# Expert phase: double-buffered queue rows, a separate index buffer for the add-back, and gathers issued ahead of adds on the Pool queue

A Trainium2 kernel in raw Bass, reviewed for correctness before it was run.

## The reference

~~~python
import numpy as np
import jax
import jax.numpy as jnp
def _softmax(x, axis=-1):
    return jax.nn.softmax(x, axis=axis)
def _gelu(x):
    return jax.nn.gelu(x, approximate=True)
def _silu(x):
    return jax.nn.silu(x)
def _sigmoid(x):
    return jax.nn.sigmoid(x)
def _layernorm(x, axis=-1, eps=1e-05):
    m = jnp.mean(x, axis=axis, keepdims=True)
    v = jnp.var(x, axis=axis, keepdims=True)
    return (x - m) / jnp.sqrt(v + eps)
def _scatter_add(tgt, idx, src, axis=0):
    return tgt.at[idx].add(src)
def _segment_sum(src, seg, n):
    return jax.ops.segment_sum(src, seg, n)
kernel_name = 'mk_gnn_ffn_d1_gnn_r32_d0d9a0'
def setup_inputs(seed: int=0):
    np.random.seed(seed)
    _w = jnp.asarray
    def _rec_inputs():
        import jax
        import jax.numpy as jnp
        _gk = jax.random.key(seed)
        x = -0.0003713 + 1 * jax.random.normal(jax.random.fold_in(_gk, 1), (3125, 256), jnp.float32)
        _s = jax.random.randint(jax.random.fold_in(_gk, 2), (25000,), 0, 3125, jnp.int32)
        _d = jax.random.randint(jax.random.fold_in(_gk, 3), (25000,), 0, 3125, jnp.int32)
        _loop = jnp.arange(3125, dtype=jnp.int32)
        src = jnp.concatenate([_s, _d, _loop])
        dst = jnp.concatenate([_d, _s, _loop])
        _o = jnp.argsort(dst, stable=True)
        src = src[_o]
        dst = dst[_o]
        edge_weight1 = 0.000937891 + 0.999965 * jax.random.normal(jax.random.fold_in(_gk, 12), (53125, 1), jnp.float32)
        return (x, src, dst, edge_weight1)
    x, src, dst, edge_weight1 = _rec_inputs()
    def _L0_gnn_setup():
        import jax, jax.numpy as jnp
        import numpy as np
        N_NODES = 50000
        N_EDGES = 25000
        D_IN = 256
        D_OUT = 256
        key = jax.random.key(seed)
        ks = jax.random.split(key, 8)
        feat = jax.random.normal(ks[0], (N_NODES, D_IN), dtype=jnp.float32)
        weight = jax.random.normal(ks[1], (N_EDGES, 1), dtype=jnp.float32)
        src = jax.random.randint(ks[2], (N_EDGES,), 0, N_NODES, dtype=jnp.int32)
        dst = jax.random.randint(ks[3], (N_EDGES,), 0, N_NODES, dtype=jnp.int32)
        W_pool = jax.random.normal(ks[4], (D_IN, D_IN), dtype=jnp.float32) * 0.05
        b_pool = jnp.zeros((D_IN,), dtype=jnp.float32)
        W_self = jax.random.normal(ks[5], (D_OUT, D_IN), dtype=jnp.float32) * 0.05
        b_self = jnp.zeros((D_OUT,), dtype=jnp.float32)
        W_neigh = jax.random.normal(ks[6], (D_OUT, D_IN), dtype=jnp.float32) * 0.05
        b_neigh = jnp.zeros((D_OUT,), dtype=jnp.float32)
        return {'feat': feat, 'weight': weight, 'src': src, 'dst': dst, 'W_pool': W_pool, 'b_pool': b_pool, 'W_self': W_self, 'b_self': b_self, 'W_neigh': W_neigh, 'b_neigh': b_neigh}
    _L0_gnn_all = _L0_gnn_setup()
    _L0_gnn_in = {k: v for k, v in _L0_gnn_all.items() if k in ('W_pool', 'b_pool', 'W_self', 'b_self', 'W_neigh', 'b_neigh')}
    del _L0_gnn_all
    def _L0_ffn_setup():
        import jax, jax.numpy as jnp
        import numpy as np
        TOP_K = 2
        key = jax.random.key(seed)
        ks = jax.random.split(key, 4)
        B, L, D, H, E = (8, 128, 256, 1024, 8)
        s = 0.02
        return {'x': jax.random.normal(ks[0], (B, L, D), jnp.float32), 'Wg': jax.random.normal(ks[1], (D, E), jnp.float32) * s, 'bg': jnp.zeros((E,), jnp.float32), 'W1': jax.random.normal(ks[2], (E, D, H), jnp.float32) * s, 'b1': jnp.zeros((E, H), jnp.float32), 'W2': jax.random.normal(ks[3], (E, H, D), jnp.float32) * s, 'b2': jnp.zeros((E, D), jnp.float32)}
    _L0_ffn_all = _L0_ffn_setup()
    _L0_ffn_in = {k: v for k, v in _L0_ffn_all.items() if k in ('Wg', 'bg', 'W1', 'b1', 'W2', 'b2')}
    del _L0_ffn_all
    return {'x': x, 'src': src, 'dst': dst, 'edge_weight1': edge_weight1, 'L0_gnn_W_pool': _L0_gnn_in['W_pool'], 'L0_gnn_b_pool': _L0_gnn_in['b_pool'], 'L0_gnn_W_self': _L0_gnn_in['W_self'], 'L0_gnn_b_self': _L0_gnn_in['b_self'], 'L0_gnn_W_neigh': _L0_gnn_in['W_neigh'], 'L0_gnn_b_neigh': _L0_gnn_in['b_neigh'], 'L0_ffn_Wg': _L0_ffn_in['Wg'], 'L0_ffn_bg': _L0_ffn_in['bg'], 'L0_ffn_W1': _L0_ffn_in['W1'], 'L0_ffn_b1': _L0_ffn_in['b1'], 'L0_ffn_W2': _L0_ffn_in['W2'], 'L0_ffn_b2': _L0_ffn_in['b2']}
def reference(x, src, dst, edge_weight1, L0_gnn_W_pool, L0_gnn_b_pool, L0_gnn_W_self, L0_gnn_b_self, L0_gnn_W_neigh, L0_gnn_b_neigh, L0_ffn_Wg, L0_ffn_bg, L0_ffn_W1, L0_ffn_b1, L0_ffn_W2, L0_ffn_b2):
    import jax
    import jax.numpy as jnp
    def _L0_gnn_ref(feat, weight, src, dst, W_pool, b_pool, W_self, b_self, W_neigh, b_neigh):
        import jax, jax.numpy as jnp
        import numpy as np
        N_NODES = 50000
        N_EDGES = 25000
        D_IN = 256
        D_OUT = 256
        n = feat.shape[0]
        h = jax.nn.relu(feat @ W_pool.T + b_pool)
        m = h[src] * weight
        neigh = jax.ops.segment_max(m, dst, num_segments=n)
        deg = jax.ops.segment_sum(jnp.ones((src.shape[0],), feat.dtype), dst, num_segments=n)
        neigh = jnp.where((deg > 0)[:, None], neigh, jnp.zeros((), feat.dtype))
        return feat @ W_self.T + b_self + (neigh @ W_neigh.T + b_neigh)
    def _L0_ffn_ref(x, Wg, bg, W1, b1, W2, b2):
        import jax, jax.numpy as jnp
        import numpy as np
        TOP_K = 2
        B, L, D = x.shape
        E = W1.shape[0]
        xf = x.reshape(-1, D)
        gate_logits = xf @ Wg + bg
        top_w, top_i = jax.lax.top_k(gate_logits, TOP_K)
        top_w = jax.nn.softmax(top_w, axis=-1)
        w_dense = jnp.sum(jax.nn.one_hot(top_i, E, dtype=xf.dtype) * top_w[..., None], axis=1)
        out = jnp.zeros_like(xf)
        for e in range(E):
            h = jax.nn.gelu(xf @ W1[e] + b1[e], approximate=False)
            out = out + w_dense[:, e:e + 1] * (h @ W2[e] + b2[e])
        return out.reshape(B, L, D)
    x = x + _L0_gnn_ref(_layernorm(x, axis=-1), edge_weight1, src, dst, L0_gnn_W_pool, L0_gnn_b_pool, L0_gnn_W_self, L0_gnn_b_self, L0_gnn_W_neigh, L0_gnn_b_neigh)
    x = x + _L0_ffn_ref(_layernorm(x, axis=-1)[None], L0_ffn_Wg, L0_ffn_bg, L0_ffn_W1, L0_ffn_b1, L0_ffn_W2, L0_ffn_b2)[0]
    return x
_drawn_inputs = setup_inputs
def setup_inputs(seed=0):
    import zlib
    import numpy as np
    out = dict(_drawn_inputs(seed))
    spreads = {'L0_gnn_b_pool': (0.0, 0.1),
     'L0_gnn_b_self': (0.0, 0.1),
     'L0_gnn_b_neigh': (0.0, 0.1),
     'L0_ffn_bg': (0.0, 0.272),
     'L0_ffn_b1': (0.0, 0.527),
     'L0_ffn_b2': (0.0, 0.1)}
    factors = {}
    for name, (base, spread) in spreads.items():
        noise = np.random.default_rng([zlib.crc32(name.encode()), seed]).standard_normal(out[name].shape)
        drawn = base * np.exp(spread * noise) if base else spread * noise
        out[name] = jnp.asarray(drawn.astype(out[name].dtype))
    for name, factor in factors.items():
        out[name] = (out[name] * factor).astype(out[name].dtype)
    return out
~~~

## The kernel before

This version passed the check below.

Parts that the change does not touch are left out, as marked.

~~~python
import concourse.bass as bass
from concourse import mybir
from contextlib import ExitStack
F32 = mybir.dt.float32
BF16 = mybir.dt.bfloat16
F16 = mybir.dt.float16
I32 = mybir.dt.int32
U32 = mybir.dt.uint32
ALU = mybir.AluOpType
ACT = mybir.ActivationFunctionType
AX = mybir.AxisListType
P = 128
N, D = 3125, 256
KD = D // P
NT = -(-N // P)
TAIL = N - (NT - 1) * P
E = 53125
COLS = 416
ETAIL = E - (P - 1) * COLS
G = 16
GROUPS = COLS // G
NEXP, HID = 8, 1024
KH = HID // P
CAP = NT * P
MOE_TILES = (2 * N + NEXP * (P - 1)) // P
TABLE = (NEXP * NT + MOE_TILES) * P
CH = 5
XSCALE = 1024.0
TOP = 13
EPS = 1e-5
NEG = -3.0e38
NOWHERE = 1.0e6
PAD_DST = 8191
PIECES = 8
RING = 4
TURNS = MOE_TILES // RING
CREDIT = 2
def gnn_moe(nc, x, src, dst, ew, Wp, bp, Ws, bs, Wn, bn, Wg, bg, W1, b1, W2, b2, out):
    ctx = ExitStack()
    with ctx:
        def sb(name, shape, dt=F32):
            return ctx.enter_context(nc.sbuf_tensor(name, shape, dt))
        def sem(name):
            return ctx.enter_context(nc.semaphore(name))
        def sems(name, n):
            return [sem(f"{name}{i}") for i in range(n)]
        h_dram = nc.dram_tensor("h_rows", (NT * P, D), F32).ap()
        run_dram = nc.dram_tensor("running_max", (P * COLS, D), F32).ap()
        x2_dram = nc.dram_tensor("ffn_in", (NT * P, D), F32).ap()
        w2_split = nc.dram_tensor("w2_parts", (NEXP, P, 2 * KH * D), F16).ap()
        table = nc.dram_tensor("queues", (TABLE, 2), F32).ap()
# ... lines 52 to 54 left out
        ARENA = W2_AT + NEXP * KH * D
        arena = sb("arena", [P, ARENA])
        at = [B1_AT]
        def carve(shape, dt=F32):
            n = 1
            for s in shape:
# ... lines 61 to 93 left out
        WCH = KD * HID
# ... lines 95 to 111 left out
        LATE = 2
# ... lines 113 to 184 left out
        ps = ctx.enter_context(nc.psum_tensor("ps", [P, 8, 512], F32))
# ... lines 186 to 201 left out
        def linker(eng, base=None, s=s_dv, count=dv):
            def link(ins):
                count[0] += 1
                ins.then_inc(s, 1)
                eng.wait_ge(s, count[0] if base is None else base + count[0])
            return link
        s_past = sem("waits_passed")
        def settle(eng):
            eng.sem_inc(s_past, 1)
        def turns(eng, count):
            yield 0
            with eng.Fori(1, count) as it:
                yield it
        CHUNK = NT // 5
# ... lines 216 to 218 left out
        TABLE_W = TABLE * 2 // P
# ... lines 220 to 228 left out
        def col(t, n):
            return t[:, bass.ds(n, 1)]
        def tile_of(t, n):
            return t[:, bass.ds(n, 1), :].rearrange("p a d -> p (a d)")
        with nc.Block() as block:
            @block.sync
            def _(sp):
# ... lines 236 to 250 left out
                def store(n, q):
                    sp.wait_ge(s_hr, n + 1 + CREDIT)
                    sp.dma_start(tile_of(h_v, n), hr[:, q, :]).then_inc(s_hst[q], 16)
                with sp.Fori(0, NT // 2) as it:
                    for q in range(2):
# ... lines 256 to 409 left out
        PIECE = WCH // PIECES
        HIGH_AT, BASE_AT = 8, 11
        WLINKS = 4
        EXPONENT = 0xFF << 23
# ... lines 414 to 416 left out
        IOTA_H = iota_r[:, 0:32].unsqueeze(1).to_broadcast([P, G, 32])
        FIRST, LAST = 0, NEXP - 1
# ... lines 419 to 425 left out
        with nc.Block() as block:
            @block.sync
            def _(sp):
# ... lines 429 to 437 left out
                def body(it, weights):
                    for k in range(2):
# ... lines 440 to 442 left out
                        if weights and (k == 0 or it is not LAST):
                            load_weights(it + k, 1 - k)
                        sp.dma_start(run_v[:, bass.ds(g * G, G), :], run[:, k, :, :]).then_inc(s_rst[k], 16)
                        if weights and k == 0 and it is not FIRST:
                            store_w2(it)
# ... lines 448 to 458 left out
            def _(pool):
                last_h, last_run = pool.to_reg(NT * P - 1), pool.to_reg(P * COLS - 1)
                with pool.Fori(0, GROUPS // 2) as it:
                    for k in range(2):
                        g = it * 2 + k
                        pool.tensor_copy(idxg[:, k, :], src_i[:, bass.ds(g * G, G)]).then_inc(s_idx, 1)
                        pool.wait_ge(s_idx, g + 1)
                        for s in range(G):
# ... lines 467 to 482 left out
            def _(act):
                act.sem_inc(s_scaled, G)
                act.wait_ge(s_ep, 1)
                def high(e, k):
# ... lines 487 to 489 left out
                    part = w2st[:, 0, :] if k else w1_p[:, bass.ds(e, 1), 0, :].rearrange("p e k -> p (e k)")
                    act.activation(part, wst[:, k, :], ACT.Copy, scale=wsc[:, k, 0:1]).then_inc(s_whi[k], 1)
                def body(it, weights):
                    for k in range(2):
# ... lines 494 to 496 left out
                        for s in range(G):
                            act.wait_ge(s_gat[s], g * 16 + 16)
                            act.activation(run[:, k, s, :], gath[:, s, :], ACT.Copy,
                                           scale=col(w_e, g * G + s)).then_inc(s_scaled, 1)
                            if s == 2:
                                act.wait_ge(s_btp, g + 1)
                                act.activation(xT[:, 0, :, :].rearrange("p c t -> p (c t)"), ps[:, 6, 0:D],
                                               ACT.Copy).then_inc(s_bxT, 1)
                            if weights and s == HIGH_AT and not (it is FIRST and k == 0):
                                high(it - 1 + k, 1 - k)
                groups(act, body, lambda: high(NEXP - 1, 1))
# ... lines 508 to 510 left out
            def _(dve):
# ... lines 512 to 566 left out
                def chunk_exponent(it, k):
                    dve.wait_ge(s_wq, (it * 2 + k) * WLINKS + 3)
                    dve.tensor_scalar(wm1[:, 0:1].bitcast(I32), wm1[:, 1:2].bitcast(I32), EXPONENT, None,
                                      ALU.bitwise_and).then_inc(s_wq, 1)
                def chunk_scale(it, k):
                    dve.wait_ge(s_wq, (it * 2 + k) * WLINKS + 4)
                    dve.tensor_scalar(sc1[:, k, 0:1].bitcast(I32), wm1[:, 0:1].bitcast(I32), -1.0,
                                      float((2 * 127 + TOP) << 23), ALU.mult, ALU.add).then_inc(s_wm1, 1)
                    dve.tensor_scalar(sc1[:, k, 1:2].bitcast(I32), wm1[:, 0:1].bitcast(I32), -float(TOP << 23),
                                      None, ALU.add).then_inc(s_wm1, 1)
                def chunk_keep(it, k):
# ... lines 578 to 580 left out
                def chunk_low(it, k, i):
                    if i == 0:
                        dve.wait_ge(s_whi[k], it + 1)
                    at = slice(i * PIECE, (i + 1) * PIECE)
                    part = [w2st[:, a, at] if k else w1_p[:, bass.ds(it, 1), a, at].rearrange("p e k -> p (e k)")
                            for a in range(2)]
                    last = dve.scalar_tensor_tensor(out=part[1], in0=wst[:, k, at], scalar=wsc[:, k, 0:1],
# ... lines 588 to 602 left out
                def body(it, weights):
                    for k in range(2):
                        g = it * 2 + k
                        dve.tensor_scalar(xn[:, 0, :], tile_of(xs, g), col(mean, g), col(rstd, g),
                                          ALU.subtract, ALU.mult).then_inc(s_bxn, 1)
                        for s in range(G):
# ... lines 609 to 614 left out
                            if s == 0:
                                dve.wait_ge(s_cnt, g)
                                hi = hi_f[:, bass.ds(g * G, G)].unsqueeze(2).to_broadcast([P, G, 32])
                                dve.tensor_tensor(oh_hi, hi, IOTA_H, ALU.is_equal)
                            last = dve.tensor_scalar(oh_lo[:, s, :], iota_b[:, :], col(lo_f, g * G + s), None,
# ... lines 620 to 622 left out
                            if weights:
                                this_chunk(it, k, s)
                                if not (it is FIRST and k == 0):
                                    chunk_before(it - 1 + k, 1 - k, s)
                            if s == BASE_AT:
                                dve.wait_ge(s_by, g + 1)
                                dve.tensor_tensor(tile_of(xs, g), tile_of(xs, g), ps[:, 4, 0:D], ALU.add)\
                                   .then_inc(s_q2, 1)
                            if s == BASE_AT + 1:
                                dve.wait_ge(s_q2, g + 1)
                                dve.tensor_tensor(tile_of(xs, g), tile_of(xs, g), bsn_b[:, 0, :], ALU.add)\
                                   .then_inc(s_bx, 1)
                def last_chunk():
# ... lines 636 to 661 left out
            def _(pe):
# ... lines 663 to 674 left out
                def body(it, weights):
                    for k in range(2):
# ... lines 677 to 686 left out
                        last.then_inc(s_by, 1)
                        if weights and not (it is FIRST and k == 0):
                            spread(it - 1 + k, 1 - k)
                        if weights:
# ... lines 691 to 713 left out
                last.then_inc(s_ct, 1)
        s_ei, s_ng = sem("end_index_ready"), sems("neigh_gathered", 2)
        s_ngm, s_ntp, s_nT = sem("neigh_masked"), sem("neigh_transposed"), sem("neighT_ready")
        s_ny, s_x1, s_x1s = sem("neigh_product"), sem("x1_ready"), sem("x1_stored")
        s_var2, s_std2, s_nst = sem("variances2_ready"), sem("deviations2_ready"), sem("statistics2_taken")
        s_x2, s_x2p, s_x2T, s_x2s = sem("x2_ready"), sem("x2_transposed"), sem("x2T_ready"), sems("x2_stored", 2)
        s_gu = sem("gate_product")
        s_gl, s_lg = sem("gate_products"), sem("gate_products_read")
# ... lines 722 to 728 left out
        ROUTE = 20
# ... lines 730 to 733 left out
        EARLY = NEXP - LATE
        with nc.Block() as block:
            @block.sync
            def _(sp):
                def store_x1(n):
                    sp.wait_ge(s_x1, n + 1 + CREDIT)
                    sp.dma_start(tile_of(out_v, n), tile_of(xs, n)).then_inc(s_x1s, 16)
                def store_x2(n, q):
                    sp.wait_ge(s_x2, n + 1 + CREDIT)
                    sp.dma_start(tile_of(x2_v, n), xn[:, q, :]).then_inc(s_x2s[q], 16)
                with sp.Fori(0, NT - 1) as n:
                    store_x1(n)
                sp.wait_ge(s_x1, NT + CREDIT)
# ... lines 747 to 751 left out
                load(w2_p[:, 0:EARLY], w2_split[0:EARLY].rearrange("e p k -> p e k"), s_w)
                with sp.Fori(0, NT // 2) as it:
                    for q in range(2):
                        store_x2(it * 2 + q, q)
# ... lines 756 to 761 left out
            def _(pool):
                last_row = pool.to_reg(P * COLS - 1)
                def neigh(n, q):
                    pool.wait_ge(s_ngm, n - 1 + CREDIT)
                    pool.tensor_copy(ei[:, q:q + 1], col(end_i, n)).then_inc(s_ei, 1)
                    pool.wait_ge(s_ei, n + 1)
                    settle(pool)
                    pool.indirect_dma_start(ng[:, q, :], None, run_dram,
                                            bass.IndirectOffsetOnAxis(ei[:, q:q + 1], 0),
                                            bounds_check=last_row, oob_is_err=False).then_inc(s_ng[q], 16)
                with pool.Fori(0, NT // 2) as it:
                    for q in range(2):
                        neigh(it * 2 + q, q)
                neigh(NT - 1, 0)
                last_entry = pool.to_reg(TABLE - 1)
                with pool.Fori(1, NT // CH + 1) as chunk:
                    pool.wait_ge(s_sl, chunk)
                    settle(pool)
                    for t in range(CH):
                        for c in range(2):
                            pool.indirect_dma_start(table, bass.IndirectOffsetOnAxis(slot_i[:, c, t:t + 1], 0),
                                                    entry[:, c, t, :], None, bounds_check=last_entry,
                                                    oob_is_err=False).then_inc(s_sc, 16)
                pool.wait_ge(s_sc, 16 * 2 * NT)
            @block.scalar
            def _(act):
                act.sem_inc(s_ngm, CREDIT)
                act.sem_inc(s_x2T, CREDIT)
                def mask(it, n, q):
                    act.wait_ge(s_ng[q], it * 16 + 16)
                    act.wait_ge(s_ntp, n - 1 + CREDIT)
                    act.activation(ngm[:, q, :], ng[:, q, :], ACT.Copy, scale=col(dmask, n)).then_inc(s_ngm, 1)
                with act.Fori(0, NT // 2) as it:
                    for q in range(2):
                        mask(it, it * 2 + q, q)
# ... lines 797 to 804 left out
                def chunk_of(chunk, par):
                    for t in range(CH):
                        evac(chunk * CH + t, (par + t) % 2)
                    act.wait_ge(s_dif, chunk + 1)
                    act.activation(th, diff, ACT.Tanh, scale=0.5).then_inc(s_th, 1)
                with act.Fori(0, NT // CH // 2) as it:
                    for par in range(2):
                        chunk_of(it * 2 + par, par)
                chunk_of(NT // CH - 1, 0)
            @block.vector
            def _(dve):
# ... lines 816 to 822 left out
                def add(n, q):
                    dve.wait_ge(s_ny, n + 1 + CREDIT)
                    dve.tensor_tensor(tile_of(xs, n), tile_of(xs, n), ps[:, 4 + q, 0:D], ALU.add).then_inc(s_x1, 1)
                    dve.wait_ge(s_x1, n + 1 + CREDIT)
                    dve.bn_stats(st[:, bass.ds(n, 1), :].rearrange("p a b -> p (a b)"), tile_of(xs, n))\
                       .then_inc(s_nst, 1)
                evac(0, 0)
                with dve.Fori(0, NT // 2) as it:
                    for q in range(2):
                        evac(it * 2 + q + 1, 1 - q)
# ... lines 833 to 846 left out
                def norm(it, n, q):
                    dve.wait_ge(s_x2p, n - 1 + CREDIT)
                    dve.wait_ge(s_x2s[q], 16 * it)
                    dve.tensor_scalar(xn[:, q, :], tile_of(xs, n), col(mean, n), col(rstd, n),
                                      ALU.subtract, ALU.mult).then_inc(s_x2, 1)
                iota_e = iota_r[:, 0:NEXP].unsqueeze(1).to_broadcast([P, CH, NEXP])
                def route(chunk):
                    def link(ins):
                        rn[0] += 1
                        ins.then_inc(s_rc, 1)
                        dve.wait_ge(s_rc, chunk * ROUTE + rn[0])
                        settle(dve)
                    rn[0] = 0
                    dve.wait_ge(s_gl, chunk + 1)
# ... lines 861 to 875 left out
                    link(dve.tensor_tensor(member, oh[:, 0], oh[:, 1], ALU.add))
                    ok = valid[:, bass.ds(chunk * CH, CH)]
                    dve.tensor_tensor(member, member, ok.unsqueeze(2).to_broadcast([P, CH, NEXP]), ALU.mult)\
                       .then_inc(s_mem, 1)
# ... lines 880 to 899 left out
                    for c in range(2):
                        last = dve.tensor_copy(entry[:, c, :, 0], tok_f[:, bass.ds(chunk * CH, CH)])
                    link(last)
                    link(dve.tensor_scalar(entry[:, 1, :, 1], th, 0.5, 0.5, ALU.mult, ALU.add))
# ... lines 904 to 907 left out
                norm(0, 0, 0)
                for pair in turns(dve, NT // CH // 2):
                    for par in range(2):
                        for t in range(CH):
# ... lines 912 to 925 left out
                link(dve.tensor_tensor_scan(tl[:, 2, :], tl[:, 1, :], tl[:, 3, :], 0.0, ALU.add, ALU.add))
                shape = [1, MOE_TILES, NEXP - 1]
                link(dve.tensor_tensor(m_cmp[0:1, :, 0:NEXP - 1], tl[:, 2:3, 0:NEXP - 1].to_broadcast(shape),
                                       iota_r[0:1, 0:MOE_TILES].unsqueeze(2).to_broadcast(shape), ALU.is_le))
                link(dve.tensor_tensor(m_mul[0:1, :, 0:NEXP - 1], m_cmp[0:1, :, 0:NEXP - 1],
                                       tl[:, 1:2, 0:NEXP - 1].to_broadcast(shape), ALU.mult))
                link(dve.memset(tab_e[:, MOE_TILES:], 0.0))
                link(dve.tensor_reduce(tab_e[:, 0:MOE_TILES], m_cmp[0:1, :, 0:NEXP - 1], AX.X, ALU.add))
                link(dve.tensor_reduce(tab_f[:, 1, :], m_mul[0:1, :, 0:NEXP - 1], AX.X, ALU.add))
                link(dve.tensor_tensor(tab_f[:, 1, :], iota_r[0:1, 0:MOE_TILES], tab_f[:, 1, :], ALU.subtract))
                link(dve.tensor_scalar(tab_f[:, 1, :], tab_f[:, 1, :], float(P), None, ALU.mult))
                link(dve.scalar_tensor_tensor(out=tab_f[:, 2, :], in0=tab_e[:, 0:MOE_TILES], scalar=float(CAP),
                                              in1=tab_f[:, 1, :], op0=ALU.mult, op1=ALU.add))
                link(dve.tensor_copy(pack_f[:, :], tab_e[:, RING::RING]))
                for j in reversed(range(RING)):
                    link(dve.scalar_tensor_tensor(out=pack_f[:, :], in0=pack_f[:, :], scalar=float(NEXP),
                                                  in1=tab_e[:, j:MOE_TILES:RING], op0=ALU.mult, op1=ALU.add))
                link(dve.tensor_copy(packs[:, :], pack_f[:, :]))
                link(dve.tensor_copy(r_tab[:, :], tab_f[:, 2, :]))
                link(dve.scalar_tensor_tensor(out=bnd[:, 0, :], in0=inv1[:, :], scalar=float(D) * 2.0 ** (TOP + 1),
                                              in1=b1max[:, :], op0=ALU.mult, op1=ALU.add))
                link(dve.tensor_scalar(bnd[:, 1, :], bnd[:, 0, :], 2.0 ** -60, None, ALU.max))
                link(dve.tensor_scalar(bnd[:, 2, :].bitcast(I32), bnd[:, 1, :].bitcast(I32), EXPONENT, None,
                                       ALU.bitwise_and))
                link(dve.tensor_scalar(sh[:, :].bitcast(I32), bnd[:, 2, :].bitcast(I32), -1.0,
                                       float((2 * 127 + TOP) << 23), ALU.mult, ALU.add))
                link(dve.tensor_scalar(bnd[:, 3, :].bitcast(I32), bnd[:, 2, :].bitcast(I32), -float(TOP << 23), None,
                                       ALU.add))
                link(dve.tensor_scalar(k1[:, :], inv1[:, :], 1.0 / XSCALE, None, ALU.mult))
                link(dve.tensor_tensor(k2[:, :], inv2[:, :], bnd[:, 3, :], ALU.mult))
            @block.tensor
            def _(pe):
# ... lines 958 to 973 left out
                turn(0, 0)
                with pe.Fori(0, NT // 2) as it:
                    for q in range(2):
                        turn(it * 2 + q + 1, 1 - q)
                        product(it * 2 + q, q)
                product(NT - 1, 0)
                def turn2(n, q):
                    pe.wait_ge(s_x2, n + 1 + CREDIT)
                    pe.wait_ge(s_x2T, n - 1 + CREDIT)
                    for c in range(KD):
                        last = pe.transpose(ps[:, 6 + q, c * P:(c + 1) * P], xn[:, q, c * P:(c + 1) * P],
                                            ident[:, :])
                    last.then_inc(s_x2p, 1)
                def gate(n, q, t):
                    pe.wait_ge(s_x2T, n + 1 + CREDIT)
                    for c in range(KD):
                        last = pe.matmul(ps[:, 4, t * NEXP:(t + 1) * NEXP], xT[:, q, c, :], wg_s[:, c, :],
                                         start=(c == 0), stop=(c == KD - 1))
                    last.then_inc(s_gu, 1)
                def chunk_of(chunk, par, final=False):
                    pe.wait_ge(s_lg, chunk + 1)
                    for t in range(CH):
                        n = chunk * CH + t
                        if not (final and t == CH - 1):
                            turn2(n + 1, (par + t + 1) % 2)
                        gate(n, (par + t) % 2, t)
                    pe.wait_ge(s_gu, chunk * CH + CH + CREDIT)
                    pe.sem_inc(s_gl, 1)
                    pe.wait_ge(s_mem, chunk + 1)
                    flat = member.rearrange("p t e -> p (t e)")
                    pe.matmul(ps[:, 2, 0:CH * NEXP], tri_lt[:, :], flat, start=True, stop=True)
                    pe.matmul(ps[:, 3, 0:CH * NEXP], ones[:, :], flat, start=True, stop=True).then_inc(s_rk, 1)
                pe.sem_inc(s_lg, 1)
                pe.wait_ge(s_x1, NT + CREDIT)
                pe.wait_ge(s_nT, NT + CREDIT)
                turn2(0, 0)
                with pe.Fori(0, NT // CH // 2) as it:
                    for par in range(2):
                        chunk_of(it * 2 + par, par)
                chunk_of(NT // CH - 1, 0, True)
        s_tab, s_tok = sems("queue_rows_loaded", RING), sem("tokens_ready")
        s_xg, s_tok0 = sems("tokens_gathered", RING), sem("token_buffers_cleared")
        s_xp, s_xh, s_xe = sem("tokens_transposed"), sem("tokensT_high"), sem("tokensT_ready")
        s_hp, s_pre, s_gel = sem("hidden_product"), sem("hidden_biased"), sem("hidden_ready")
        s_gp, s_hh, s_hl = sem("hidden_transposed"), sem("hiddenT_high"), sem("hiddenT_ready")
        s_w2 = sem("last_w2_loaded")
        s_yp, s_yb, s_yw = sem("out_product"), sem("out_biased"), sem("out_weighted")
        s_add = sems("out_added", 2)
        at_xs = [0]
        xs_flat = xs[:, :, :].rearrange("p t d -> p (t d)")
        def over_x(*shape, dt=F32):
            n = 1
            for s in shape:
                n *= s
            v = xs_flat[:, at_xs[0]:at_xs[0] + n]
            at_xs[0] += n
            if dt != F32:
                v = v.bitcast(dt)
            if len(shape) == 2:
                v = v.rearrange("p (a b) -> p a b", b=shape[1])
            elif len(shape) == 3:
                v = v.rearrange("p (a b c) -> p a b c", b=shape[1], c=shape[2])
            return v
        rows = over_x(RING, 2)
        toks = over_x(RING, 2, dt=I32)
        tg = over_x(RING, D)
        tgT = over_x(2 * KD * P, dt=F16)\
            .rearrange("p (q a c t) -> p q a c t", q=2, a=2, c=KD)
        pre = over_x(HID)
        hid = over_x(HID)
        hidT = over_x(KH * P, dt=F16).rearrange("p (a c t) -> p a c t", a=2, c=KH)
        yb = over_x(2, D)
        yw = over_x(2, D)
        assert at_xs[0] <= (NT + 1) * D
        XP, HP, GP, YP = (0, 7), 1, 3, 5
        HALF = KH // 2
        with nc.Block() as block:
            @block.sync
            def _(sp):
                def load_rows(n, u):
                    r = sp.value_load(r_tab[0:1, bass.ds(n, 1)], min_val=0, max_val=TABLE - P)
                    sp.dma_start(rows[:, u, :], table[bass.ds(r, P), :]).then_inc(s_tab[u], 16)
                for u in range(RING):
                    load_rows(u, u)
                with sp.Fori(0, MOE_TILES // RING - 1) as it:
                    for u in range(RING):
                        sp.wait_ge(s_yw, it * RING + u + 1 + CREDIT)
                        settle(sp)
                        sp.wait_ge(s_tok, it * RING + u + 1)
                        settle(sp)
                        load_rows(it * RING + u + RING, u)
            @block.gpsimd
            def _(pool):
                last_tok = pool.to_reg(N - 1)
                pool.memset(tg[:, :, :], 0.0).then_inc(s_tok0, 1)
                pool.wait_ge(s_tok0, 1)
                def gather(it, n, u):
                    pool.wait_ge(s_tab[u], it * 16 + 16)
                    settle(pool)
                    pool.tensor_copy(toks[:, u, 0:1], rows[:, u, 0:1]).then_inc(s_tok, 1)
                    pool.wait_ge(s_xp, n + 1)
                    pool.wait_ge(s_tok, n + 1)
                    settle(pool)
                    pool.indirect_dma_start(tg[:, u, :], None, x2_dram,
                                            bass.IndirectOffsetOnAxis(toks[:, u, 0:1], 0),
                                            bounds_check=last_tok, oob_is_err=False).then_inc(s_xg[u], 16)
                def add_rows(it, n, u):
                    pool.wait_ge(s_yw, n + 1 + CREDIT)
                    pool.wait_ge(s_add[1 - u % 2], it * 32 + (u + 1) // 2 * 16)
                    settle(pool)
                    pool.indirect_dma_start(out, bass.IndirectOffsetOnAxis(toks[:, u, 0:1], 0),
                                            yw[:, u % 2, :], None, bounds_check=last_tok, oob_is_err=False,
                                            compute_op=ALU.add).then_inc(s_add[u % 2], 16)
                for u in range(RING):
                    gather(0, u, u)
                for it in turns(pool, MOE_TILES // RING - 1):
                    for u in range(RING):
                        n = it * RING + u
                        add_rows(it, n, u)
                        pool.wait_ge(s_add[u % 2], it * 32 + u // 2 * 16 + 16)
                        gather(it + 1, n + RING, u)
                for u in range(RING):
                    add_rows(MOE_TILES // RING - 1, MOE_TILES - RING + u, u)
                for q in range(2):
                    pool.wait_ge(s_add[q], MOE_TILES // 2 * 16)
            def pipeline(eng, tokens, between, hidden, output):
                def turn(it, last=False):
                    pack = eng.value_load(packs[0:1, bass.ds(it, 1)], min_val=0, max_val=NEXP ** (RING + 1) - 1)
                    e = [(pack >> (3 * j)) & (NEXP - 1) for j in range(RING + 1)]
                    for u in range(RING):
                        n = it * RING + u
                        if not last or u + 2 < RING:
                            tokens(it, n + 2, u + 2)
                        between(n, e[u])
                        if not last or u + 1 < RING:
                            hidden(n + 1, (u + 1) % 2, e[u + 1])
                        output(it, n, u, e[u])
                for it in turns(eng, TURNS - 1):
                    turn(it)
                turn(TURNS - 1, True)
            def first_expert(eng):
                return eng.value_load(packs[0:1, 0:1], min_val=0, max_val=NEXP ** (RING + 1) - 1) & (NEXP - 1)
            @block.scalar
            def _(act):
                act.dma_start(w2_p[:, EARLY:NEXP], w2_split[EARLY:NEXP].rearrange("e p k -> p e k"))\
                   .then_inc(s_w2, 16)
                act.sem_inc(s_yw, CREDIT)
                def high_x(it, n, u):
                    act.wait_ge(s_xp, n + 1 + RING)
                    act.wait_ge(s_hp, 2 * (n - 1 + CREDIT))
                    act.activation(tgT[:, u % 2, 0].rearrange("p c t -> p (c t)"), ps[:, XP[u % 2], 0:D], ACT.Copy,
                                   scale=XSCALE).then_inc(s_xh, 1)
                def gelu(n, q, e):
                    for half in range(2):
                        act.wait_ge(s_pre, 2 * n + half + 1)
                        if half == 0:
                            act.wait_ge(s_gp, 2 * n)
                        act.activation(hid[:, half * 512:(half + 1) * 512], pre[:, half * 512:(half + 1) * 512],
                                       ACT.Gelu).then_inc(s_gel, 1)
                def high_h(n, e):
                    for half in range(2):
                        act.wait_ge(s_gp, 2 * n + half + 1)
                        if half == 0:
                            act.wait_ge(s_yp, n)
                        settle(act)
                        act.activation(hidT[:, 0, half * HALF:half * HALF + HALF, :].rearrange("p c t -> p (c t)"),
                                       ps[:, GP + half, :], ACT.Copy, scale=col(sh, e)).then_inc(s_hh, 1)
                def weigh(it, n, u, e):
                    act.wait_ge(s_yb, n + 1)
                    act.wait_ge(s_tab[u], it * 16 + 16)
                    act.wait_ge(s_add[u % 2], it * 32 + u // 2 * 16)
                    act.activation(yw[:, u % 2, :], yb[:, u % 2, :], ACT.Copy,
                                   scale=rows[:, u, 1:2]).then_inc(s_yw, 1)
                high_x(0, 0, 0)
                high_x(0, 1, 1)
                gelu(0, 0, None)
                pipeline(act, high_x, high_h, gelu, weigh)
            @block.vector
            def _(dve):
                dve.sem_inc(s_xe, CREDIT)
                def low_x(it, n, u):
                    dve.wait_ge(s_xh, n + 1)
                    dve.scalar_tensor_tensor(out=tgT[:, u % 2, 1].rearrange("p c t -> p (c t)"),
                                             in0=ps[:, XP[u % 2], 0:D], scalar=XSCALE,
                                             in1=tgT[:, u % 2, 0].rearrange("p c t -> p (c t)"),
                                             op0=ALU.mult, op1=ALU.subtract).then_inc(s_xe, 1)
                def bias_h(n, q, e):
                    for half in range(2):
                        dve.wait_ge(s_hp, 2 * (n + CREDIT) + half + 1)
                        dve.wait_ge(s_gel, 2 * n)
                        b = b1_s[:, bass.ds(e, 1), half * 512:(half + 1) * 512].rearrange("p a h -> p (a h)")
                        dve.scalar_tensor_tensor(out=pre[:, half * 512:(half + 1) * 512], in0=ps[:, HP + half, :],
                                                 scalar=col(k1, e), in1=b, op0=ALU.mult, op1=ALU.add)\
                           .then_inc(s_pre, 1)
                def low_h(n, e):
                    for half in range(2):
                        dve.wait_ge(s_hh, 2 * n + half + 1)
                        part = [hidT[:, a, half * HALF:half * HALF + HALF, :].rearrange("p c t -> p (c t)")
                                for a in range(2)]
                        dve.scalar_tensor_tensor(out=part[1], in0=ps[:, GP + half, :], scalar=col(sh, e),
                                                 in1=part[0], op0=ALU.mult, op1=ALU.subtract).then_inc(s_hl, 1)
                def bias_y(it, n, u, e):
                    dve.wait_ge(s_yp, n + 1)
                    dve.wait_ge(s_yw, n - 1 + CREDIT)
                    dve.scalar_tensor_tensor(out=yb[:, u % 2, :], in0=ps[:, YP + u % 2, 0:D], scalar=col(k2, e),
                                             in1=b2_s[:, bass.ds(e, 1), :].rearrange("p a d -> p (a d)"),
                                             op0=ALU.mult, op1=ALU.add).then_inc(s_yb, 1)
                low_x(0, 0, 0)
                low_x(0, 1, 1)
                bias_h(0, 0, first_expert(dve))
                pipeline(dve, low_x, low_h, bias_h, bias_y)
            @block.tensor
            def _(pe):
                pe.sem_inc(s_xp, RING)
                pe.sem_inc(s_hp, 2 * CREDIT)
                def turn_x(it, n, u):
                    pe.wait_ge(s_xg[u % RING], (it + u // RING) * 16 + 16)
                    pe.wait_ge(s_xe, n - 1 + CREDIT)
                    for c in range(KD):
# ... lines 1193 to 1195 left out
                PASSES = ((0, 0), (0, 1), (1, 0))
                def up(n, q, e):
                    pe.wait_ge(s_xe, n + 1 + CREDIT)
                    pe.wait_ge(s_pre, 2 * n)
                    for half in range(2):
                        for c in range(KD):
                            for a, b in PASSES:
                                w = w1_p[:, bass.ds(e, 1), b, c * HID + half * 512:c * HID + (half + 1) * 512]
                                last = pe.matmul(ps[:, HP + half, :], tgT[:, q, a, c, :],
                                                 w.rearrange("p a h -> p (a h)"), start=(c + a + b == 0),
# ... lines 1206 to 1215 left out
                def down(it, n, u, e):
                    pe.wait_ge(s_yw, n - 1 + CREDIT)
                    for c in range(KH):
                        if c % HALF == 0:
                            pe.wait_ge(s_hl, 2 * n + c // HALF + 1)
                        for a, b in PASSES:
                            w = w2_p[:, bass.ds(e, 1), b * WCH + c * D:b * WCH + (c + 1) * D]
                            last = pe.matmul(ps[:, YP + u % 2, 0:D], hidT[:, a, c, :], w.rearrange("p a d -> p (a d)"),
                                             start=(c + a + b == 0), stop=(c == KH - 1 and (a, b) == PASSES[-1]))
# ... lines 1225 to 1230 left out
_INS = ['x', 'src', 'dst', 'edge_weight1', 'L0_gnn_W_pool', 'L0_gnn_b_pool', 'L0_gnn_W_self', 'L0_gnn_b_self',
        'L0_gnn_W_neigh', 'L0_gnn_b_neigh', 'L0_ffn_Wg', 'L0_ffn_bg', 'L0_ffn_W1', 'L0_ffn_b1', 'L0_ffn_W2',
        'L0_ffn_b2']
def kernel(**inputs):
    import numpy as _np
    import concourse.bacc as _bacc
    from concourse import mybir as _mybir
    from concourse.bass_utils import run_bass_kernel_spmd as _run
    nc = _bacc.Bacc("TRN2", target_bir_lowering=False, num_devices=1)
    arrays, args = {}, []
    for name in _INS:
        a = _np.ascontiguousarray(inputs[name])
        arrays[f"in_{name}_dram"] = a
        args.append(nc.dram_tensor(f"in_{name}_dram", a.shape, _mybir.dt.from_np(a.dtype), kind="ExternalInput").ap())
    args.append(nc.dram_tensor("out_dram", (N, D), F32, kind="ExternalOutput").ap())
    gnn_moe(nc, *args)
    r = _run(nc, [arrays], core_ids=[0])
    return r.results[0]["out_dram"]
~~~

## The change

The change takes the output scatter-add off the path that feeds the next token gather. Queue rows get two sets of slots, chosen by the parity of the turn, so the rows for the next turn can load while the current turn is still being weighed. The add-back copies its row indices into its own two-slot `back` buffer, so `toks` is free as soon as its gather ends. Pool then issues the gather for tile n+4 before the add for tile n and no longer waits for each add to finish before the next gather.

~~~diff
--- before.py
+++ after.py
@@ -1017,9 +1017,9 @@
         s_hp, s_pre, s_gel = sem("hidden_product"), sem("hidden_biased"), sem("hidden_ready")
         s_gp, s_hh, s_hl = sem("hidden_transposed"), sem("hiddenT_high"), sem("hiddenT_ready")
         s_w2 = sem("last_w2_loaded")
         s_yp, s_yb, s_yw = sem("out_product"), sem("out_biased"), sem("out_weighted")
-        s_add = sems("out_added", 2)
+        s_add, s_back = sems("out_added", 2), sem("out_tokens_ready")
         at_xs = [0]
         xs_flat = xs[:, :, :].rearrange("p t d -> p (t d)")
         def over_x(*shape, dt=F32):
             n = 1
@@ -1033,10 +1033,11 @@
                 v = v.rearrange("p (a b) -> p a b", b=shape[1])
             elif len(shape) == 3:
                 v = v.rearrange("p (a b c) -> p a b c", b=shape[1], c=shape[2])
             return v
-        rows = over_x(RING, 2)
+        rows = over_x(2 * RING, 2)
         toks = over_x(RING, 2, dt=I32)
+        back = over_x(2, 2, dt=I32)
         tg = over_x(RING, D)
         tgT = over_x(2 * KD * P, dt=F16)\
             .rearrange("p (q a c t) -> p q a c t", q=2, a=2, c=KD)
         pre = over_x(HID)
@@ -1046,55 +1047,62 @@
         yw = over_x(2, D)
         assert at_xs[0] <= (NT + 1) * D
         XP, HP, GP, YP = (0, 7), 1, 3, 5
         HALF = KH // 2
+        def row_slot(it, u):
+            return (it & 1) * RING + u
         with nc.Block() as block:
             @block.sync
             def _(sp):
-                def load_rows(n, u):
+                def load_rows(it, n, u):
                     r = sp.value_load(r_tab[0:1, bass.ds(n, 1)], min_val=0, max_val=TABLE - P)
-                    sp.dma_start(rows[:, u, :], table[bass.ds(r, P), :]).then_inc(s_tab[u], 16)
+                    sp.dma_start(tile_of(rows, row_slot(it, u)), table[bass.ds(r, P), :]).then_inc(s_tab[u], 16)
                 for u in range(RING):
-                    load_rows(u, u)
-                with sp.Fori(0, MOE_TILES // RING - 1) as it:
+                    load_rows(0, u, u)
+                for it in turns(sp, TURNS - 1):
                     for u in range(RING):
-                        sp.wait_ge(s_yw, it * RING + u + 1 + CREDIT)
+                        n = it * RING + u
+                        sp.wait_ge(s_tok, n + 1)
                         settle(sp)
-                        sp.wait_ge(s_tok, it * RING + u + 1)
-                        settle(sp)
-                        load_rows(it * RING + u + RING, u)
+                        if it is not 0:
+                            sp.wait_ge(s_yw, n - RING + 1 + CREDIT)
+                            settle(sp)
+                        load_rows(it + 1, n + RING, u)
             @block.gpsimd
             def _(pool):
                 last_tok = pool.to_reg(N - 1)
                 pool.memset(tg[:, :, :], 0.0).then_inc(s_tok0, 1)
                 pool.wait_ge(s_tok0, 1)
                 def gather(it, n, u):
                     pool.wait_ge(s_tab[u], it * 16 + 16)
+                    if n is not u:
+                        pool.wait_ge(s_xg[u], it * 16)
                     settle(pool)
-                    pool.tensor_copy(toks[:, u, 0:1], rows[:, u, 0:1]).then_inc(s_tok, 1)
+                    pool.tensor_copy(toks[:, u, 0:1], tile_of(rows, row_slot(it, u))[:, 0:1]).then_inc(s_tok, 1)
                     pool.wait_ge(s_xp, n + 1)
                     pool.wait_ge(s_tok, n + 1)
                     settle(pool)
                     pool.indirect_dma_start(tg[:, u, :], None, x2_dram,
                                             bass.IndirectOffsetOnAxis(toks[:, u, 0:1], 0),
                                             bounds_check=last_tok, oob_is_err=False).then_inc(s_xg[u], 16)
                 def add_rows(it, n, u):
-                    pool.wait_ge(s_yw, n + 1 + CREDIT)
                     pool.wait_ge(s_add[1 - u % 2], it * 32 + (u + 1) // 2 * 16)
                     settle(pool)
-                    pool.indirect_dma_start(out, bass.IndirectOffsetOnAxis(toks[:, u, 0:1], 0),
+                    pool.tensor_copy(back[:, u % 2, 0:1], tile_of(rows, row_slot(it, u))[:, 0:1]).then_inc(s_back, 1)
+                    pool.wait_ge(s_back, n + 1)
+                    pool.wait_ge(s_yw, n + 1 + CREDIT)
+                    settle(pool)
+                    pool.indirect_dma_start(out, bass.IndirectOffsetOnAxis(back[:, u % 2, 0:1], 0),
                                             yw[:, u % 2, :], None, bounds_check=last_tok, oob_is_err=False,
                                             compute_op=ALU.add).then_inc(s_add[u % 2], 16)
                 for u in range(RING):
                     gather(0, u, u)
-                for it in turns(pool, MOE_TILES // RING - 1):
+                for it in turns(pool, TURNS - 1):
                     for u in range(RING):
-                        n = it * RING + u
-                        add_rows(it, n, u)
-                        pool.wait_ge(s_add[u % 2], it * 32 + u // 2 * 16 + 16)
-                        gather(it + 1, n + RING, u)
+                        gather(it + 1, it * RING + u + RING, u)
+                        add_rows(it, it * RING + u, u)
                 for u in range(RING):
-                    add_rows(MOE_TILES // RING - 1, MOE_TILES - RING + u, u)
+                    add_rows(TURNS - 1, MOE_TILES - RING + u, u)
                 for q in range(2):
                     pool.wait_ge(s_add[q], MOE_TILES // 2 * 16)
             def pipeline(eng, tokens, between, hidden, output):
                 def turn(it, last=False):
@@ -1142,9 +1150,9 @@
                     act.wait_ge(s_yb, n + 1)
                     act.wait_ge(s_tab[u], it * 16 + 16)
                     act.wait_ge(s_add[u % 2], it * 32 + u // 2 * 16)
                     act.activation(yw[:, u % 2, :], yb[:, u % 2, :], ACT.Copy,
-                                   scale=rows[:, u, 1:2]).then_inc(s_yw, 1)
+                                   scale=tile_of(rows, row_slot(it, u))[:, 1:2]).then_inc(s_yw, 1)
                 high_x(0, 0, 0)
                 high_x(0, 1, 1)
                 gelu(0, 0, None)
                 pipeline(act, high_x, high_h, gelu, weigh)
~~~

## The check

The check is the build for the chip, then a run in the instruction-level simulator with its race detector on. The run must end, and the outputs must be finite and agree with the reference within bounds. The ways it can end:

A. it passes
B. a data race: two accesses to the same memory (SBUF, PSUM or DRAM) that nothing orders, a PSUM bank conflict among them
C. a semaphore race: a wait that different increments can meet, or an increment or clear that is not ordered with a wait and can change what the wait sees
D. deadlock or hang: instructions wait on each other for ever, whether the build finds the cycle, the simulator stops, or the run times out
E. NaN or inf turns up in an output or on the way
F. wrong values: finite, but they differ from the reference by more than the check allows
G. a read of memory that was never written or still holds another tile's data, or an access out of bounds
H. the build refuses the kernel: no space, an operand or instruction that the hardware rules do not allow, or a check of the builder such as low-precision accumulation
I. the chip stops the program with an error

## The review, before the run

Constants: MOE_TILES = 7266 // 128 = 56, RING = 4, TURNS = 14. Tile n = 4·it + u uses `rows` slot `(it & 1) * RING + u`, so tiles n and n+8 share a slot.

**`rows` (least trusted).** The SP DMA in `load_rows` writes a slot, and three reads follow:
- Pool's copy into `toks` in `gather`.
- Act's `scale=` in `weigh`.
- The new Pool copy into `back` in `add_rows`.

Before loading tile n+4 over tile n-4, SP waits `sp.wait_ge(s_tok, n + 1)` and `sp.wait_ge(s_yw, n - RING + 1 + CREDIT)`.
- The first covers the `toks` copies of tiles up to n.
- The second covers `weigh` of tile n-4, since s_yw is k+3 after tile k.
- The `back` copy of tile n-4 needs its own edge. Pool's order is `gather(it + 1, ...)` and then `add_rows(it, ...)`, so the `toks` copy of tile n comes before the `back` copy of tile n-4. The s_tok wait therefore stops one step short.

`weigh` does not close the gap. It waits on s_yb, s_tab and the add of tile n-6, and never on `back`. Inside `add_rows` the copy precedes `pool.wait_ge(s_yw, n + 1 + CREDIT)`, so copy and `weigh` are concurrent. s_back is waited on only by Pool, and s_past by nobody.

First instance: SP at it=1, u=0 (n=4) waits for s_tok ≥ 5 and s_yw ≥ 3, then loads tile 8 into slot 0. s_tok reaches 5 at the `toks` copy of tile 4. Pool then still has the s_xp wait, the gather DMA and the s_add wait before it reads slot 0 for tile 0's `back`. Nothing orders that read before the DMA write. The pattern repeats for all 48 loads with it ≥ 1. In time the copy probably runs well before `weigh` ends, so values would likely be right, but a detector that follows semaphores should report it.

**`toks`.** Rewritten after `pool.wait_ge(s_xg[u], it * 16)`, so the previous gather from that slot has ended. `n is not u` skips only the first four. Safe.

**`tg`.** Still guarded by s_xp ≥ n+1, which with RING credits means tile n-4 is transposed. Safe.

**`back`, `yw`, `out`.** Each add waits for the add of tile n-1 through the other parity, and that add waited for n-2. Two `back` slots suffice and accumulations into `out` stay serial. `weigh` waits for add n-2 before reusing `yw`. The final waits are 28·16 per parity. Safe.

**s_tab.** Load it+1 of slot u starts only after Pool has seen all 16 of load it, through s_tok. It may now increment before `weigh` of turn it waits, but the threshold it·16+16 can only be reached by load it. A stricter checker might object, so a small chance remains.

**Deadlock.** `gather` n+4 needs s_tab from a load that needs `weigh` n-4, and s_xp for tile n. `add_rows` n needs `weigh` n, whose chain needs gathers only up to about n+2, already issued. No cycle. SP and Pool both run turns 0 to 12, giving loads and gathers up to turn 13.

**Build.** `&` on a runtime value and a dynamic `[P,1]` scale already appear in the kernel (`packs` decoding, `col(sh, e)`). The slot maximum is 7 of 8. The `over_x` total is 5660 floats against 6656. `it is not 0` behaves as meant with the literal 0 from `turns`.

**Reads and numerics.** Pool's `back` read follows its own earlier s_tab wait in `gather`, so the bytes were written. Index conversion and arithmetic are unchanged.

Chances: A 9%, B 79%, C 6%, D 1%, E 0.5%, F 1%, G 1%, H 2%, I 0.5%.

Forecast: B

## The result

The version failed with a data race.

~~~text
RaceCondition: Single-core race (core 0)
WRITE(xs) without proper synchronization with prior op READ(xs) which is Pool instruction #577, but this WRITE is only synchronized with Pool instructions through #575. The current op is SDMA packets on HWDGE queue of SP (qSPDynamicHW) engines 0,1,2,3,4,5,6,7,8,9,10,11,12,13,14,15 (#152 on engine 0).
Prior Instruction I-4870 :  PL TensorCopy out=[dt.int32@xs_set+24:[[6656, 128], [1, 1]]] in=[dt.float32@xs_set:[[6656, 128], [1, 1]]]  update:S[out_tokens_ready]++1
Current Instruction I-4723 :  SP DMACopy out=[dt.float32@xs_set:R[SP_tmp_4717][[6656, 128], [1, 2]], R64[SP_bcreg0_lo:SP_bcreg0_hi]] in=[dt.float32@queues_set:R[SP_tmp_4721][[2, 128], [1, 2]], R64[SP_bcreg0_lo:SP_bcreg0_hi]] queue=qSPDynamicHW mode=Copy oob_is_err=True cce_op=AluOpType.bypass single_packet=False ant_dge_precooked=True  update:S[queue_rows_loaded0]+=16
~~~

## The repair

A later version passed the same check. Against the failing version:

~~~diff
--- before.py
+++ after.py
@@ -1060,18 +1060,20 @@
                     load_rows(0, u, u)
                 for it in turns(sp, TURNS - 1):
                     for u in range(RING):
                         n = it * RING + u
                         sp.wait_ge(s_tok, n + 1)
                         settle(sp)
                         if it is not 0:
                             sp.wait_ge(s_yw, n - RING + 1 + CREDIT)
                             settle(sp)
+                            sp.wait_ge(s_back, n - RING + 1)
+                            settle(sp)
                         load_rows(it + 1, n + RING, u)
             @block.gpsimd
             def _(pool):
                 last_tok = pool.to_reg(N - 1)
                 pool.memset(tg[:, :, :], 0.0).then_inc(s_tok0, 1)
                 pool.wait_ge(s_tok0, 1)
                 def gather(it, n, u):
                     pool.wait_ge(s_tab[u], it * 16 + 16)
                     if n is not u:
~~~

## Why

The change gives `rows` a third reader and leaves the writer's waits covering only two.

Before, a `rows` slot was read twice: by Pool's copy into `toks` and by Act's `weigh`. SP waited on `s_tok` and `s_yw` before it loaded the slot again, one wait per reader. The add took its indices from `toks` and did not touch `rows`.

After the change, `add_rows` reads the slot a third time: `pool.tensor_copy(back[:, u % 2, 0:1], tile_of(rows, row_slot(it, u))[:, 0:1]).then_inc(s_back, 1)`. SP still waits only on `sp.wait_ge(s_tok, n + 1)` and `sp.wait_ge(s_yw, n - RING + 1 + CREDIT)`. `s_back` is waited on by Pool alone.

**The reported pair, counted out.**
- `rows` takes 16 floats and `toks` 8, so `back` starts at 24. The prior instruction writes `xs_set+24` and reads `xs_set` at a fixed offset 0, which is slot 0.
- Fixed offsets come from the turns written outside the loop, 0 and 13. Turn 13 uses slots 4 to 7, so this copy is tile 0's, in turn 0 with u = 0.
- The current instruction has a register destination and updates `queue_rows_loaded0`, so it is a u = 0 load inside SP's loop. The first such load is at it = 1, n = 4: tile 8, into `row_slot(2, 0)`, which is slot 0.

That load waits for s_tok ≥ 5 and s_yw ≥ 3. `s_tok` reaches 5 at Pool's `toks` copy for tile 4. Pool's order is `gather(it + 1, it * RING + u + RING, u)` and then `add_rows(it, it * RING + u, u)`, so tile 0's `back` copy stands after that point, behind the gather's indirect DMA. This fits "through #575" against read #577, with one indirect DMA between the two copies; the tool's numbering rule is not shown.

The s_yw wait does not help. `s_yw` reaches 3 after `weigh` of tile 0, and `weigh` waits on `s_yb`, `s_tab` and `s_add`. For tile 0 its `s_add` threshold is 0, so it does not follow the copy. In Pool's code the copy stands before `pool.wait_ge(s_yw, n + 1 + CREDIT)`, so that wait orders nothing in front of SP.

**The repair.** It adds `sp.wait_ge(s_back, n - RING + 1)`. `s_back` has no credit and stands at k + 1 when tile k's copy completes, so the threshold n - 3 means the copy of tile n-4 has ended. Tile n-4 is the previous occupant of the slot that tile n+4 takes; for tile 8 the wait is s_back ≥ 1. This is a true read-before-write edge on the missing pair, so it cures the fault and does not merely quiet the check.

The wait sits under `if it is not 0`, which is right: the turn-0 loads fill slots 4 to 7 for the first time. It adds no cycle. The copy of tile n-4 needs the gather of tile n, whose rows were loaded one SP turn earlier, and the add of tile n-5; neither needs the load of tile n+4. The passing run agrees.

The added `settle(sp)` follows the pattern of the neighbouring waits and only increments `s_past`, on which no printed line waits. The runs do not show whether the repair needs it.

Also not settled: whether an early load would ever overwrite the indices before the copy reads them. In the reported pair the tool names the copy's read as the prior op; the run ended there, so no output values are shown.

## On a chip

It could do harm: if Pool falls behind, the `back` copy could read tile n+4's row indices, and tile n-4's results would then be added to other tokens' rows, or dropped where an index is out of bounds, with no error raised (`oob_is_err=False`). This rests on the code and on the Trainium skill's "Trainium Architecture — The Big Picture", which says the engines run in parallel and synchronise only through semaphores. How often the timing would allow it is not run.

## The review in hindsight

The review was right and named the exact pair. The deciding step was to list all three readers of a `rows` slot and ask for each one which SP wait covers it. It then placed the third reader in Pool's code order: "The s_tok wait therefore stops one step short."

It also closed the tempting way out by checking what `weigh` waits on and finding no tie to `back`. Its first instance, tile 8's load over tile 0's copy in slot 0, is the pair in the tool's message.

One remark stays unconfirmed: "In time the copy probably runs well before `weigh` ends, so values would likely be right". The tool names the copy's read as the prior op in the reported pair, which fits, but no output values are shown. In the first instance the s_add wait it lists for Pool has threshold 0 and delays nothing. Neither point touches the forecast.

The small chance left for a semaphore race on `s_tab` did not materialise; the repaired version passed without any change there.

## What to carry to other kernels

When a change adds a reader to a buffer that is reloaded, list every reader of a slot again and match each with a wait on the writer's side. A wait on an earlier instruction of the same engine does not cover a read that stands later in that engine's order. If two operations on one queue swap places, as the gather and the add do here, recount what each existing wait still implies.
